# A change to a kernel

A Trainium2 kernel in Tile for eight cores. Each change is traced through the code before it is run; then its result is given, and at the end why.

## The inputs

From the reference program:

~~~python
kernel_name = 'mk_conv_preact_d2_conv_nchw512_6dc32e'
_drawn_inputs = setup_float32
def setup_float32(seed: int = 0):
    np.random.seed(seed)
    _w = jnp.asarray
    def _rec_inputs():
        import jax
        import jax.numpy as jnp
        _gk = jax.random.key(0)
        x = -9.26e-05 + 0.9999 * jax.random.normal(jax.random.fold_in(_gk, 1), (32, 512, 48, 48), jnp.float32)
        return x
    x = _rec_inputs()
    def _L0_conv_setup():
        import jax, jax.numpy as jnp
        import numpy as np
        K = 3
        M = 4
        key = jax.random.key(0)
        ks = jax.random.split(key, 10)
        N, C, H, W = (32, 512, 48, 48)
        Cm = C // M
        P = 512
        sc = 0.05
        x = jax.random.normal(ks[0], (N, C, H, W), jnp.float32)
        Wc = jax.random.normal(ks[1], (Cm, C), jnp.float32) * sc
        bc = jax.random.normal(ks[2], (Cm,), jnp.float32) * sc
        Wkk = jax.random.normal(ks[3], (K * K,), jnp.float32) * sc
        bkk = jax.random.normal(ks[4], (K * K,), jnp.float32) * sc
        Wck = jax.random.normal(ks[5], (Cm, 2), jnp.float32) * sc
        bck = jax.random.normal(ks[6], (Cm,), jnp.float32) * sc
        b_ad = jax.random.normal(ks[7], (Cm,), jnp.float32) * sc
        Wf = jax.random.normal(ks[8], (P, Cm), jnp.float32) * sc
        bf = jax.random.normal(ks[9], (P,), jnp.float32) * sc
        return {'x': x, 'Wc': Wc, 'bc': bc, 'Wkk': Wkk, 'bkk': bkk, 'Wck': Wck, 'bck': bck, 'b_ad': b_ad, 'Wf': Wf, 'bf': bf}
    _L0_conv_all = _L0_conv_setup()
    _L0_conv_in = {k: v for k, v in _L0_conv_all.items() if k in ('Wc', 'bc', 'Wkk', 'bkk', 'Wck', 'bck', 'b_ad', 'Wf', 'bf', )}
    del _L0_conv_all
    def _L1_conv_setup():
        import jax, jax.numpy as jnp
        import numpy as np
        key = jax.random.key(0)
        k1, k2 = jax.random.split(key)
        B, Cin, Cout, K, H, W = (32, 16, 16, 3, 256, 256)
        x = jax.random.normal(k1, (1, B * Cin, H, W), dtype=jnp.float32)
        kernels = jax.random.normal(k2, (B * Cout, Cin, K, K), dtype=jnp.float32)
        return {'x': x, 'kernels': kernels, 'batch_size': B}
    _L1_conv_all = _L1_conv_setup()
    _L1_conv_in = {k: v for k, v in _L1_conv_all.items() if k in ('kernels', )}
    del _L1_conv_all
    return {
        "x": x,
        "L0_conv_Wc": _L0_conv_in["Wc"],
        "L0_conv_bc": _L0_conv_in["bc"],
        "L0_conv_Wkk": _L0_conv_in["Wkk"],
        "L0_conv_bkk": _L0_conv_in["bkk"],
        "L0_conv_Wck": _L0_conv_in["Wck"],
        "L0_conv_bck": _L0_conv_in["bck"],
        "L0_conv_b_ad": _L0_conv_in["b_ad"],
        "L0_conv_Wf": _L0_conv_in["Wf"],
        "L0_conv_bf": _L0_conv_in["bf"],
        "L1_conv_kernels": _L1_conv_in["kernels"],
    }
def setup_float32(seed=0):
    import zlib
    import numpy as np
    out = dict(_drawn_inputs(seed))
    spreads = {}
    factors = {'L0_conv_bc': 8.0,
     'L0_conv_Wkk': 64.0,
     'L0_conv_bkk': 27.782,
     'L0_conv_b_ad': 44.279,
     'L0_conv_bf': 24.515}
    for name, (base, spread) in spreads.items():
        noise = np.random.default_rng([zlib.crc32(name.encode()), seed]).standard_normal(out[name].shape)
        drawn = base * np.exp(spread * noise) if base else spread * noise
        out[name] = jnp.asarray(drawn.astype(out[name].dtype))
    for name, factor in factors.items():
        out[name] = (out[name] * factor).astype(out[name].dtype)
    return out
def setup_inputs():
    return {k: jnp.asarray(v).astype(jnp.bfloat16) for k, v in setup_float32(0).items()}
~~~

## The kernel

This version passes the check below.

~~~python
import concourse.bass as bass
import concourse.tile as tile
from concourse import mybir
from concourse.libnrt import (
    PhysicalAddress,
    get_dma_mask_from_physical,
    logical_to_physical_core_id,
)
BF = mybir.dt.bfloat16
F32 = mybir.dt.float32
ALU = mybir.AluOpType
ACT = mybir.ActivationFunctionType
AX = mybir.AxisListType
ENG = mybir.EngineType
NS = 4
NB = 4
HW = 2304
CH = [(0, 10), (10, 10), (20, 10), (30, 10), (40, 8)]
TAPS = [(-1, -1), (-1, 0), (-1, 1), (0, -1), (0, 1), (1, -1), (1, 0), (1, 1), (0, 0)]
def pieces(s, b):
    if b > 1:
        return ((0, 3),)
    return ((0, 1), (1, 2), (2, 3))
def input_shard_spec():
    return {"x": (("core_a", "core_b", "hbm"), None, None, None)}
def _select(nc, t, pattern, conds, base_val):
    nc.gpsimd.memset(t, base_val)
    for base, mult, steps in conds:
        nc.gpsimd.affine_select(t, t, [[s, n] for s, n in zip(steps, pattern)], ALU.is_ge, 0.0, base=base,
                                channel_multiplier=mult)
def kernel(tc, ins, outs):
    nc = tc.nc
    out = outs[0]
    x = ins["x"]
    from contextlib import ExitStack
    with ExitStack() as es:
        wp = es.enter_context(tc.sbuf_pool(name="wts", bufs=1))
        xp = es.enter_context(tc.sbuf_pool(name="xp", bufs=1))
        sp = es.enter_context(tc.sbuf_pool(name="work", bufs=1))
        st = es.enter_context(tc.sbuf_pool(name="stat", bufs=2))
        rp = es.enter_context(tc.sbuf_pool(name="recv", bufs=1))
        su = es.enter_context(tc.sbuf_pool(name="setup", bufs=1))
        psA = psL = es.enter_context(tc.psum_pool(name="psA", bufs=6))
        psS = es.enter_context(tc.psum_pool(name="psS", bufs=2))
        slots = [[rp.tile([128, HW], BF, name=f"slot{c}_{i}") for i in range(2)] for c in range(1, 8)]
        _compute(tc, nc, ins, x, wp, xp, sp, st, su, psA, psL, psS, out, slots)
def _compute(tc, nc, ins, x, wp, xp, sp, st, su, psA, psL, psS, out, slots, exchange=True):
        X = [[xp.tile([128, HW], BF, name=f"X{s}_{b}") for b in range(NB)] for s in range(NS)]
        def load(s):
            for b in range(NB):
                nc.sync.dma_start(X[s][b][:], x[s, b * 128:(b + 1) * 128].rearrange("c h w -> c (h w)"))
        ones_f = wp.tile([128, 1], F32, name="ones_f")
        nc.vector.memset(ones_f[:], 1.0)
        warm = wp.tile([128, 1], F32, name="warm")
        nc.scalar.activation(warm[:], ones_f[:], ACT.Abs_reciprocal_sqrt)
        wc_sb = su.tile([128, 512], BF, name="wc_sb")
        for b in range(NB):
            for lo, hi in (((0, 768), (768, HW)) if b == 0 else ((0, HW),)):
                nc.sync.dma_start(X[0][b][:, lo:hi],
                                  x[0, b * 128:(b + 1) * 128].rearrange("c h w -> c (h w)")[:, lo:hi])
            if b == 1:
                nc.sync.dma_start(wc_sb[:], ins["L0_conv_Wc"][:, :])
        wf_sb = su.tile([128, 4, 128], BF, name="wf_sb")
        nc.sync.dma_start(wf_sb[:], ins["L0_conv_Wf"].rearrange("(b p) c -> p b c", p=128))
        C = su.tile([12, 9], BF, name="C")
        V = su.tile([12, 128], BF, name="V")
        R = wp.tile([12, 9, 128], BF, name="R")
        with tc.manual_schedule(engines={ENG.Pool}):
            identb = wp.tile([128, 128], BF, name="identb")
            G16 = wp.tile([128, 8, 16], F32, name="G16")
            _select(nc, identb[:], [128], [(0, 1, [-1]), (0, -1, [1])], 1.0)
            _select(nc, C[:], [9], [(-1, 1, [-1]), (1, -1, [1])], 1.0)
            nc.gpsimd.affine_select(C[:], C[:], [[0, 9]], ALU.is_ge, 1.0, base=10, channel_multiplier=-1)
            _select(nc, G16[:], [8, 16], [(0, 1, [-16, 0]), (15, -1, [16, 0])], 1.0 / 16.0)
        with nc.allow_non_contiguous_dma("the columns of Wck"):
            wck = ins["L0_conv_Wck"].rearrange("o j -> j o")
            for k in (0, 10):
                nc.sync.dma_start(V[k:k + 1, :], wck[0:1, :])
            nc.sync.dma_start(V[1:10, :], wck[1:2, :].broadcast_to([9, 128]))
        nc.sync.dma_start(V[11:12, :], ins["L0_conv_bck"][:].unsqueeze(0))
        nc.sync.dma_start(C[0:1, :], ins["L0_conv_Wkk"][:].unsqueeze(0))
        nc.sync.dma_start(C[10:11, :], ins["L0_conv_bkk"][:].unsqueeze(0))
        vr = wp.tile([6, 128], BF, name="vr")
        nc.sync.dma_start(vr[0:1, :], ins["L0_conv_bc"][:].unsqueeze(0))
        nc.sync.dma_start(vr[1:2, :], ins["L0_conv_b_ad"][:].unsqueeze(0))
        nc.sync.dma_start(vr[2:6, :], ins["L0_conv_bf"].rearrange("(b p) -> b p", p=128))
        k_sb = su.tile([128, 4, 144], BF, name="k_sb")
        nc.sync.dma_start(k_sb[:], ins["L1_conv_kernels"].rearrange("(b p) i k l -> p b (i k l)", p=128))
        for s in range(1, NS):
            load(s)
        eps = wp.tile([128, 1], F32, name="eps")
        nc.vector.memset(eps[:], 1e-5)
        ones_r = wp.tile([1, 16], BF, name="ones_r")
        nc.vector.memset(ones_r[:], 1.0)
        Gn = wp.tile([128, 128], F32, name="Gn")
        bd = wp.tile([128, 4, 16], BF, name="bd")
        bd2 = su.tile([128, 4, 16], BF, name="bd2")
        s64 = wp.tile([128, 64], BF, name="s64")
        hm = wp.tile([128, 2], F32, name="hm")
        with tc.manual_schedule(engines={ENG.Pool}):
            nc.gpsimd.tensor_scalar(bd2[:], G16[:, 4:8, :], 16.0, None, op0=ALU.mult)
            nc.gpsimd.tensor_scalar(bd[:], G16[:, 0:4, :], 16.0, None, op0=ALU.mult)
            nc.gpsimd.tensor_tensor(bd[:], bd[:], bd2[:], ALU.add)
            fpad = [wp.tile([128, 50, 50], BF, name=f"fpad{i}") for i in range(2)]
            nc.gpsimd.memset(fpad[0][:, 0:50:49, :], 0.0)
            nc.gpsimd.memset(fpad[0][:, 1:49, 0:50:49], 0.0)
            nc.gpsimd.tensor_tensor(s64[:], identb[:, 0:64], identb[:, 64:128], ALU.add)
            nc.gpsimd.tensor_scalar(Gn[:], G16[:].rearrange("p a b -> p (a b)"), 1.0 / 2304.0, None, op0=ALU.mult)
            _select(nc, hm[:], [2], [(0, 1, [-64]), (63, -1, [64])], 1.0)
            nc.gpsimd.tensor_tensor(R[:], C[:].unsqueeze(2).broadcast_to([12, 9, 128]),
                                    V[:].unsqueeze(1).broadcast_to([12, 9, 128]), ALU.mult)
            KE = su.tile([128, 4, 9, 4, 16], BF, name="KE")
            for b in range(NB):
                kv = k_sb[:, b, :].rearrange("p (i t) -> p t i", t=9)
                nc.gpsimd.tensor_copy(KE[:, b], kv.unsqueeze(2).broadcast_to([128, 9, 4, 16]))
            nc.gpsimd.memset(fpad[1][:, 0:50:49, :], 0.0)
            nc.gpsimd.memset(fpad[1][:, 1:49, 0:50:49], 0.0)
        gsT = [wp.tile([12, 128], BF, name=f"gsT{i}") for i in range(2)]
        for g in gsT:
            nc.vector.memset(g[:], 1.0)
        vf = wp.tile([128, 6], F32, name="vf")
        bc, bad, bf = vf[:, 0:1], vf[:, 1:2], vf[:, 2:6]
        WcT = wp.tile([128, 4, 128], BF, name="WcT")
        WfT = wp.tile([128, 4, 128], BF, name="WfT")
        L1W = wp.tile([128, 4, 9, 64], BF, name="L1W")
        ksum = su.tile([128, 4, 16], BF, name="ksum")
        kse = su.tile([128, 4, 4, 16], BF, name="kse")
        KS2 = wp.tile([128, 4, 2, 64], BF, name="KS2")
        def transposes(pool, tag, src):
            pt = pool.tile([128, 4, 128], BF, name="pt", tag=tag)
            for b in range(NB):
                nc.tensor.transpose(pt[:, b, :], src[:, b, :], identb[:])
            return pt
        def setup_v():
            pv = psS.tile([128, 6], BF, name="pv", tag="S")
            nc.tensor.transpose(pv[:], vr[:], identb[0:6, 0:6])
            nc.vector.tensor_copy(vf[:], pv[:])
        def keep_warm(n, pool=psA, tag="A"):
            pw = pool.tile([128, 512], F32, name="pw", tag=tag)
            for _ in range(n):
                nc.tensor.matmul(pw[:, 0:128], identb[:], identb[:], start=True, stop=True)
        bdv = bd[:].rearrange("p g i -> p (g i)")
        order = [(dy + 1) * 3 + dx + 1 for (dy, dx) in TAPS]
        pas = {}
        def setup_l1_mm(b):
            pa = psL.tile([128, 8, 64], F32, name="pa", tag="A")
            pc = psS.tile([128, 64], F32, name="pc", tag="S")
            kv = KE[:, b].rearrange("p t g i -> p t (g i)")
            for t in range(9):
                for a in range(2):
                    dst = pc[64 * a:64 * a + 64, :] if t == 8 else pa[64 * a:64 * a + 64, t, :]
                    nc.tensor.matmul(dst, kv[:, order[t], :], identb[:, 64 * a:64 * a + 64], start=True, stop=True,
                                     tile_position=(0, 64 * a))
            pas[b] = (pa, pc)
        def setup_l1_ev(b):
            pa, pc = pas[b]
            nc.vector.tensor_tensor(L1W[:, b, 8, :], pc[:], bdv, ALU.mult)
            nc.vector.tensor_tensor(L1W[:, b, 0:8, :], pa[:], bdv.unsqueeze(1).broadcast_to([128, 8, 64]), ALU.mult)
        def setup_ks_sum():
            with nc.allow_low_precision("the bias matmul takes bf16 tap sums"):
                nc.vector.reduce_sum(ksum[:].rearrange("p b i -> p (b i)"),
                                     k_sb[:].rearrange("p b (i t) -> p (b i) t", t=9), axis=AX.X)
            nc.gpsimd.tensor_copy(kse[:], ksum[:].unsqueeze(2).broadcast_to([128, 4, 4, 16]))
        def setup_ks():
            pk = psL.tile([128, 4, 64], F32, name="pk", tag="A")
            for b in range(NB):
                for a in range(2):
                    nc.tensor.matmul(pk[64 * a:64 * a + 64, b, :], kse[:, b].rearrange("p g i -> p (g i)"),
                                     identb[:, 64 * a:64 * a + 64], start=True, stop=True, tile_position=(0, 64 * a))
            pas["ks"] = pk
        def setup_ks_ev():
            pk = pas["ks"]
            for a in range(2):
                nc.vector.scalar_tensor_tensor(KS2[:, :, a, :], pk[:], hm[:, a:a + 1],
                                               bdv.unsqueeze(1).broadcast_to([128, 4, 64]), ALU.mult, ALU.mult)
        G16f = G16[:].rearrange("p a b -> p (a b)")
        class S:
            pass
        def first():
            c = S()
            c.sv = st.tile([128, 4, 12], F32, name="sv")
            nc.vector.memset(c.sv[:, 1:4, 2:3], 0.0)
            norm_tiles(c)
            ops = [[op for _, op in maxops(c, X[0][b], b)] for b in range(NB)]
            pms = []
            def square(b, k, lo, hi):
                jk = sp.tile([128, HW], BF, name="jk0", tag="xpad", bufs=4)
                nc.scalar.activation(jk[:, 0:hi - lo], X[0][b][:, lo:hi], ACT.Square, scale=1.0 / 48.0,
                                     accum_out=c.sv[:, b, 1 + k:2 + k])
            def sums(b):
                pm = psS.tile([128, 128], F32, name="pm0", tag="S")[:]
                for q in range(18):
                    nc.tensor.matmul(pm, identb[:], X[0][b][:, q * 128:(q + 1) * 128], start=q == 0, stop=q == 17)
                pms.append(pm)
            def f_mm(bs, chunks):
                for i in chunks:
                    r0, nr = CH[i]
                    for b in bs:
                        nc.tensor.matmul(c.pA[i][:], c.Wcs[:, b, :], X[0][b][:, r0 * 48:(r0 + nr) * 48],
                                         start=b == 0, stop=b == NB - 1)
            square(0, 0, 0, 768)
            square(0, 1, 768, HW)
            sums(0)
            ops[0][0]()
            ops[0][1]()
            square(1, 0, 0, HW)
            sums(1)
            ops[1][0]()
            mean(c, pms[0], 0)
            ops[0][2]()
            ops[0][3]()
            ops[1][1]()
            ops[0][4]()
            ops[1][2]()
            mean(c, pms[1], 1)
            ops[1][3]()
            ops[1][4]()
            pt = transposes(psA, "A", wc_sb[:].rearrange("p (b c) -> p b c", b=4))
            square(2, 0, 0, HW)
            norm_first(c, 0, 2)
            sums(2)
            ops[2][0]()
            norm_b(c, 0, 2, pt)
            mean(c, pms[2], 2)
            sums(3)
            mean(c, pms[3], 3)
            ops[2][1]()
            square(3, 0, 0, HW)
            c.pA = [psA.tile([128, CH[i][1], 48], F32, name="pA", tag="A") for i in range(4)]
            f_mm((0, 1), (0, 1))
            norm_first(c, 2, 3)
            f_mm((0, 1), (2, 3))
            ops[3][0]()
            pw = transposes(psS, "S", wf_sb[:])
            nc.scalar.copy(WfT[:], pw[:])
            norm_b(c, 2, 3, pt)
            norm_first(c, 3, 4)
            f_mm((2,), (0, 1, 2, 3))
            ops[2][2]()
            norm_b(c, 3, 4, pt)
            setup_v()
            ops[3][1]()
            ops[2][3]()
            ops[3][2]()
            ops[2][4]()
            ops[3][3]()
            ops[3][4]()
            norm_max(c)
            nc.scalar.copy(WcT[:], pt[:])
            f_mm((3,), (0, 1, 2, 3))
            fbias(0, c)
            fconv_ev(0, c, 0, c.pA[0])
            r0, nr = CH[1]
            nc.vector.tensor_scalar(fpad[0][:, 1 + r0:1 + r0 + nr, 1:49], c.pA[1][:], c.fb[:], 0.0, op0=ALU.add,
                                    op1=ALU.max)
            c.pA.append(psA.tile([128, CH[4][1], 48], F32, name="pA", tag="A"))
            f_mm((0, 1), (4,))
            keep_warm(5, psS, "S")
            pooled(0, c)
            f_mm((2, 3), (4,))
            dynw(0, c, 0)
            dynw(0, c, 1, nc.scalar)
            dynw(0, c, 2)
            keep_warm(6, psS, "S")
            for i in (2, 3, 4):
                fconv_ev(0, c, i, c.pA[i])
            return c
        def mean_mm(c, s, b, q0=0, q1=18):
            if b == 0 and q0 == 0:
                c.pm = psS.tile([128, 3, 128], F32, name="pm3", tag="S")
            for q in range(q0, q1):
                nc.tensor.matmul(c.pm[:, b, :], identb[:], X[s][b][:, q * 128:(q + 1) * 128], start=q == 0,
                                 stop=q == 17)
        def mean(c, pm, b):
            jk2 = sp.tile([128, 128], BF, name="jk2", tag="jk2")
            nc.vector.tensor_scalar(jk2[:], pm, 1.0 / 2304.0, 0.0, op0=ALU.mult, op1=ALU.add,
                                    accum_out=c.sv[:, b, 0:1])
        def maxops(c, xt, b):
            src = xt[:].rearrange("p (a r w) -> p a (r w)", a=3, r=16)
            mx = sp.tile([128, 3, 384], BF, name="mx", bufs=2)
            def first():
                nc.vector.tensor_tensor(mx[:], src[:, :, 0:384], src[:, :, 384:768], ALU.max)
            def half(n):
                return lambda: nc.vector.tensor_tensor(mx[:, :, 0:n], mx[:, :, 0:n], mx[:, :, n:2 * n], ALU.max)
            def last():
                nc.vector.tensor_reduce(c.sv[:, b, 3:12], mx[:, :, 0:48].rearrange("p a (c w) -> p a c w", c=3),
                                        axis=AX.X, op=ALU.max)
            return [(0.67, first), (0.4, half(192)), (0.3, half(96)), (0.2, half(48)), (0.25, last)]
        def stats_tasks(s):
            c = S()
            c.sv = st.tile([128, 4, 12], F32, name="sv")
            c.sx = st.tile([128, 1], F32, name="sx")
            dve, act = [], []
            for b in range(NB):
                xt = X[s][b]
                for k in range(2):
                    def square(xt=xt, b=b, k=k):
                        jk = sp.tile([128, 1152], BF, name="jk", tag="jk")
                        nc.scalar.activation(jk[:], xt[:, k * 1152:(k + 1) * 1152], ACT.Square, scale=1.0 / 48.0,
                                             accum_out=c.sv[:, b, 1 + k:2 + k])
                    act.append((1.1, square))
                if b == 3:
                    for acc, k in ((c.sv[:, 3, 0:1], 0), (c.sx[:], 1)):
                        def vtotal(xt=xt, acc=acc, k=k):
                            mx = sp.tile([128, 3, 384], BF, name="mx", bufs=2)
                            nc.vector.tensor_scalar(mx[:].rearrange("p a j -> p (a j)"),
                                                    xt[:, k * 1152:(k + 1) * 1152], 1.0 / 2304.0, 0.0, op0=ALU.mult,
                                                    op1=ALU.add, accum_out=acc)
                        if s == 1:
                            dve.append((1.3, vtotal))
                            continue
                        def total(xt=xt, acc=acc, k=k):
                            jk = sp.tile([128, 1152], BF, name="jk", tag="jk")
                            nc.scalar.activation(jk[:], xt[:, k * 1152:(k + 1) * 1152], ACT.Copy, scale=1.0 / 2304.0,
                                                 accum_out=acc)
                        act.append((1.1, total))
                box = []
                def start(xt=xt, b=b, box=box):
                    box.extend(op for _, op in maxops(c, xt, b))
                    box[0]()
                dve.append((0.67, start))
                for i, us in ((1, 0.4), (2, 0.3), (3, 0.2), (4, 0.25)):
                    dve.append((us, lambda i=i, box=box: box[i]()))
            return c, dve, act
        def norm_tiles(c):
            c.gm = st.tile([128, 4, 3], F32, name="gm")
            c.cv = st.tile([128, 4, 10], BF, name="cv")
            c.nv = st.tile([128, 4], F32, name="nv")
            c.rstd = st.tile([128, 4], F32, name="rstd")
            c.nmb = st.tile([128, 2, 4], BF, name="nmb")
            c.Wcs = st.tile([128, 4, 128], BF, name="Wcs")
        def norm_a(c, b0, b1):
            bs = slice(b0, b1)
            gm, nv = c.gm[:, bs], c.nv[:, bs]
            pg = psS.tile([128, b1 - b0, 3], F32, name="pg", tag="S")
            nc.tensor.matmul(pg[:], G16f, c.sv[:, bs, 0:3], start=True, stop=True)
            nc.vector.tensor_copy(gm, pg[:])
            nc.vector.tensor_tensor(nv, gm[:, :, 0], gm[:, :, 0], ALU.mult)
            nc.vector.tensor_tensor(gm[:, :, 1], gm[:, :, 1], gm[:, :, 2], ALU.add)
            nc.vector.tensor_tensor(c.cv[:, bs, 0], c.sv[:, bs, 0], gm[:, :, 0], ALU.subtract)
            nc.vector.tensor_tensor(nv, nv, gm[:, :, 1], ALU.subtract)
            nc.scalar.activation(c.rstd[:, bs], nv, ACT.Abs_reciprocal_sqrt, scale=-1.0, bias=eps[:])
            nc.vector.tensor_scalar(c.nmb[:, 0, bs], gm[:, :, 0], -1.0, None, op0=ALU.mult)
        def norm_first(c, b0, b1):
            pg = psS.tile([128, b1 - b0, 3], F32, name="pg", tag="S")
            nc.tensor.matmul(pg[:], G16f, c.sv[:, b0:b1, 0:3], start=True, stop=True)
            nc.vector.tensor_copy(c.gm[:, b0:b1], pg[:])
            be = st.tile([128, b1 - b0], F32, name="be")
            nc.vector.tensor_scalar(be[:], pg[:, :, 2], eps[:], None, op0=ALU.add)
            for b in range(b0, b1):
                gm, nv = c.gm[:, b], c.nv[:, b:b + 1]
                nc.vector.scalar_tensor_tensor(nv, gm[:, 0:1], gm[:, 0:1], gm[:, 1:2], ALU.mult, ALU.subtract)
                nc.scalar.activation(c.rstd[:, b:b + 1], nv, ACT.Abs_reciprocal_sqrt, scale=-1.0,
                                     bias=be[:, b - b0:b - b0 + 1])
            bs = slice(b0, b1)
            nc.vector.tensor_tensor(c.cv[:, bs, 0], c.sv[:, bs, 0], c.gm[:, bs, 0], ALU.subtract)
            nc.vector.tensor_scalar(c.nmb[:, 0, bs], c.gm[:, bs, 0], -1.0, None, op0=ALU.mult)
        def norm_b(c, b0, b1, W):
            for b in range(b0, b1):
                nc.vector.tensor_scalar(c.Wcs[:, b, :], W[:, b, :], c.rstd[:, b:b + 1], None, op0=ALU.mult)
            nc.vector.scalar_tensor_tensor(c.nmb[:, 1, b0:b1], c.gm[:, b0:b1, 0], -1.0, c.nmb[:, 0, b0:b1], ALU.mult,
                                           ALU.subtract)
        def norm_max(c):
            nc.vector.tensor_tensor(c.cv[:, :, 1:10], c.sv[:, :, 3:12], c.gm[:, :, 0:1].broadcast_to([128, 4, 9]),
                                    ALU.subtract)
        def norm(c):
            norm_tiles(c)
            norm_a(c, 0, NB)
            norm_max(c)
            norm_b(c, 0, NB, WcT)
        def fbias(s, c):
            pf = psS.tile([128, 1], F32, name="pf", tag="S")
            for b in range(NB):
                for k in range(2):
                    nc.tensor.matmul(pf[:], c.Wcs[:, b, :], c.nmb[:, k, b:b + 1], start=(b == 0 and k == 0),
                                     stop=(b == NB - 1 and k == 1))
            c.fb = st.tile([128, 1], F32, name="fb")
            nc.vector.tensor_tensor(c.fb[:], pf[:], bc, ALU.add)
        def pooled(s, c):
            gT = gsT[s % 2]
            pq = psS.tile([128, 132], F32, name="pq", tag="S")
            for b in range(NB):
                nc.tensor.matmul(pq[0:10, 0:128], c.cv[:, b, :], c.Wcs[:, b, :], start=b == 0, stop=False)
            nc.tensor.matmul(pq[0:10, 0:128], ones_r[0:1, 0:10], vr[0:1, :], start=False, stop=True)
            nc.scalar.activation(gT[0:10, :], pq[0:10, 0:128], ACT.Relu)
        def fconv_mm(s, c, ci):
            r0, nr = CH[ci]
            pA = psA.tile([128, nr, 48], F32, name="pA", tag="A")
            for b in range(NB):
                nc.tensor.matmul(pA[:], c.Wcs[:, b, :], X[s][b][:, r0 * 48:(r0 + nr) * 48], start=b == 0,
                                 stop=b == NB - 1)
            return pA
        def fconv_ev(s, c, ci, pA):
            r0, nr = CH[ci]
            nc.scalar.activation(fpad[s % 2][:, 1 + r0:1 + r0 + nr, 1:49], pA[:], ACT.Relu, bias=c.fb[:])
        def dynw(s, c, t, eng=None):
            if t == 0:
                c.dW = st.tile([128, 9, 128], BF, name="dW", tag="dW", bufs=1)
            pd = psL.tile([128, 3, 128], F32, name="pd", tag="A")
            nc.tensor.matmul(pd[:], gsT[s % 2][:], R[:, 3 * t:3 * t + 3, :], start=True, stop=True)
            if eng is nc.scalar:
                nc.scalar.activation(c.dW[:, 3 * t:3 * t + 3, :], pd[:], ACT.Relu)
            else:
                nc.vector.tensor_scalar(c.dW[:, 3 * t:3 * t + 3, :], pd[:], 0.0, None, op0=ALU.max)
        SQ = (((0, 20), (20, 10), (30, 10), (40, 8)), ((0, 20), (20, 20), (40, 8)), ((0, 20), (20, 28)),
              ((0, 20), (20, 28)))
        def f1(s, c, b, i):
            r0, nr = CH[i]
            pX = psL.tile([128, nr, 48], F32, name="pX", tag="A")
            nc.tensor.matmul(pX[:], WfT[:, b, :], c.y[:, r0:r0 + nr, :], start=True, stop=True)
            nc.vector.scalar_tensor_tensor(
                c.xpad[b][:, 1 + r0:1 + r0 + nr, 1:49], pX[:], bf[:, b:b + 1],
                X[s][b][:, r0 * 48:(r0 + nr) * 48].rearrange("p (r w) -> p r w", w=48),
                ALU.add, ALU.add, accum_out=c.s1[b][:, i:i + 1])
        def sq(s, c, b, j):
            r0, nr = SQ[b][j]
            jk = sp.tile([128, nr, 48], BF, name="jk3", tag="jk")
            nc.scalar.activation(jk[:], c.xpad[b][:, 1 + r0:1 + r0 + nr, 1:49], ACT.Square,
                                 accum_out=c.s1[b][:, 5 + j:6 + j])
        def dyn_mm(s, c, i, between):
            r0, nr = CH[i]
            fp = fpad[s % 2]
            pA = psA.tile([128, nr, 48], F32, name="pY", tag="A")
            for t in range(9):
                dy, dx = t // 3, t % 3
                nc.tensor.matmul(pA[:], c.dW[:, t, :], fp[:, r0 + dy:r0 + dy + nr, dx:dx + 48], start=t == 0,
                                 stop=t == 8)
                if t == 5:
                    between()
            nc.scalar.activation(c.y[:, r0:r0 + nr, :], pA[:], ACT.Identity, bias=bad)
        def norm1_a(s, c, b):
            s1 = c.s1[b]
            pg1 = psS.tile([128, 9], F32, name="pg1", tag="S")
            e = 5 + len(SQ[b])
            nc.tensor.matmul(pg1[:, 0:e], Gn[:], s1[:, 0:e], start=True, stop=True)
            m1 = st.tile([128, 2], F32, name="m1")
            nc.vector.reduce_sum(m1[:, 0:1], pg1[:, 0:5], axis=AX.X)
            nc.vector.reduce_sum(m1[:, 1:2], pg1[:, 5:e], axis=AX.X)
            nv1 = st.tile([128, 1], F32, name="nv1")
            nc.vector.scalar_tensor_tensor(nv1[:], m1[:, 0:1], m1[:, 0:1], m1[:, 1:2], ALU.mult, ALU.subtract)
            xpad = c.xpad[b]
            nc.scalar.activation(xpad[:, 0:50:49, :], m1[:, 0:1].unsqueeze(2).broadcast_to([128, 2, 50]), ACT.Copy)
            r1 = st.tile([128, 1], F32, name="r1")
            nc.scalar.activation(r1[:], nv1[:], ACT.Abs_reciprocal_sqrt, scale=-1.0, bias=eps[:])
            nc.scalar.activation(xpad[:, 1:49, 0:50:49], m1[:, 0:1].unsqueeze(2).broadcast_to([128, 48, 2]), ACT.Copy)
            c.n1[b] = (m1, r1)
        def norm1_b(s, c, b):
            m1, r1 = c.n1[b]
            KW = st.tile([128, 9, 64], BF, name="KW")
            nc.vector.tensor_scalar(KW[:, 0:8, :], L1W[:, b, 0:8, :], r1[:], None, op0=ALU.mult)
            nc.vector.scalar_tensor_tensor(KW[:, 8, :], L1W[:, b, 8, :], r1[:], s64[:], ALU.mult, ALU.add)
            nc.vector.scalar_tensor_tensor(m1[:, 0:1], m1[:, 0:1], -1.0, r1[:], ALU.mult, ALU.mult)
            mr = st.tile([128, 2], BF, name="mr")
            nc.vector.tensor_copy(mr[:, 0:1], m1[:, 0:1])
            nc.vector.tensor_tensor(mr[:, 1:2], m1[:, 0:1], mr[:, 0:1], ALU.subtract)
            c.kw[b] = (KW, mr)
        def conv1(s, c, b, hooks):
            xpad = c.xpad[b]
            KW, mr = c.kw[b]
            nb1 = st.tile([128, 2], F32, name="nb1")
            for k in range(3):
                pl = [psL.tile([128, 8, 48], F32, name=f"pl{a}", tag="A") for a in range(2)]
                for t, (dy, dx) in enumerate(TAPS):
                    for a in range(2):
                        for h in range(2):
                            r0 = (16 * k + 8 * h if len(pieces(s, b)) == 3 else 24 * h + 8 * k) + 1 + dy
                            nc.tensor.matmul(
                                pl[a][64 * h:64 * h + 64], KW[64 * a:64 * a + 64, t, :],
                                xpad[64 * a:64 * a + 64, r0:r0 + 8, 1 + dx:49 + dx],
                                start=t == 0, stop=t == 8, tile_position=(64 * a, 64 * h))
                if k == 0:
                    pbz = psS.tile([128, 2], F32, name="pbz", tag="S")
                    for a in range(2):
                        for h in range(2):
                            for j in range(2):
                                nc.tensor.matmul(pbz[64 * h:64 * h + 64, a:a + 1], KS2[:, b, a, :], mr[:, j:j + 1],
                                                 start=j == 0, stop=j == 1, tile_position=(0, 64 * h))
                    nc.vector.tensor_copy(nb1[:], pbz[:])
                for a in range(2):
                    p0, p1 = next(p for p in pieces(s, b) if p[0] <= k < p[1])
                    at = p0 * 768 + (a * (p1 - p0) + k - p0) * 384
                    o = X[s][b][:, at:at + 384].rearrange("p (r w) -> p r w", w=48)
                    if (a + k) % 2 == 0 and (b % 2 or k):
                        nc.vector.tensor_scalar(o, pl[a][:], nb1[:, a:a + 1], None, op0=ALU.add)
                    else:
                        nc.scalar.activation(o, pl[a][:], ACT.Identity, bias=nb1[:, a:a + 1])
                hooks[k]()
        class Background:
            def __init__(self):
                self.q = ([], [])
                self.owed = [0.0, 0.0]
            def fill(self, dve, act):
                self.q = (dve, act)
                self.owed = [0.0, 0.0]
            def __call__(self, *us):
                for i in range(2):
                    self.owed[i] += us[i]
                    while self.q[i] and self.owed[i] > 0:
                        t, op = self.q[i].pop(0)
                        self.owed[i] -= t
                        op()
        bg = Background()
        def f_chunk(s, c, i):
            p = fconv_mm(s, c, i)
            if i == 0:
                fbias(s, c)
            fconv_ev(s, c, i, p)
            if i == 1:
                pooled(s, c)
        with tc.manual_schedule(engines={ENG.PE, ENG.DVE, ENG.Activation, ENG.Pool}):
            c = first()
            setup_ks_sum()
            n, dve, act = stats_tasks(1)
            bg.fill(dve, act)
            for s in range(NS):
                c.y = sp.tile([128, 48, 48], BF, name="y", tag="y")
                c.xpad = [sp.tile([128, 50, 50], BF, name="xpad", tag="xpad", bufs=4) for b in range(NB)]
                c.s1 = [st.tile([128, 9], F32, name="s1", bufs=5) for b in range(NB)]
                c.n1, c.kw = {}, {}
                for i in range(5):
                    def behind(i=i):
                        if i >= 1:
                            for b in range(2):
                                f1(s, c, b, i - 1)
                        if s == 0 and i == 1:
                            setup_l1_mm(0)
                            setup_l1_ev(0)
                    dyn_mm(s, c, i, behind)
                    if i >= 2:
                        sq(s, c, 0, i - 2)
                    if i == 3:
                        sq(s, c, 1, 0)
                    if i < 4:
                        bg(0.8 if s else 1.0, (1.1, 1.1, 0.5 if s else 0, 0)[i])
                def fill(b, q0, q1):
                    if n:
                        mean_mm(n, s + 1, b, q0, q1)
                    else:
                        keep_warm(q1 - q0)
                fill(0, 0, 9)
                f1(s, c, 0, 4)
                sq(s, c, 0, 3)
                f1(s, c, 1, 4)
                f1(s, c, 2, 0)
                fill(0, 9, 18)
                fill(1, 0, 8)
                norm1_a(s, c, 0)
                sq(s, c, 1, 1)
                sq(s, c, 1, 2)
                if s == 0:
                    setup_l1_mm(1)
                    setup_ks()
                    fill(1, 8, 14)
                else:
                    fill(1, 8, 18)
                    if n:
                        fill(2, 0, 12)
                norm1_b(s, c, 0)
                f1(s, c, 2, 1)
                if s == 0:
                    setup_ks_ev()
                    setup_l1_ev(1)
                def h00():
                    f1(s, c, 2, 2)
                    f1(s, c, 2, 3)
                    norm1_a(s, c, 1)
                    sq(s, c, 2, 0)
                    if n and s:
                        mean_mm(n, s + 1, 2, 12, 18)
                def h01():
                    norm1_b(s, c, 1)
                    f1(s, c, 2, 4)
                    sq(s, c, 2, 1)
                    if s == 0:
                        bg(0.7, 1.1)
                def h02():
                    if s == 0:
                        setup_l1_mm(2)
                        setup_l1_ev(2)
                        bg(0.2, 0)
                    else:
                        f1(s, c, 3, 0)
                        f1(s, c, 3, 1)
                        if n:
                            for b in range(3):
                                mean(n, n.pm[:, b, :], b)
                    bg(0.6, 1.1)
                def h10():
                    if s == 0:
                        f1(s, c, 3, 0)
                        f1(s, c, 3, 1)
                        norm1_a(s, c, 2)
                        bg(0.6, 1.1)
                    else:
                        f1(s, c, 3, 2)
                        norm1_a(s, c, 2)
                        f1(s, c, 3, 3)
                        sq(s, c, 3, 0)
                        bg(0.6, 0)
                def h11():
                    norm1_b(s, c, 2)
                    if s == 0:
                        bg(0.7, 1.1)
                    else:
                        f1(s, c, 3, 4)
                        sq(s, c, 3, 1)
                        bg(0.4, 0)
                def h12():
                    if s == 0:
                        for i in range(2, 5):
                            f1(s, c, 3, i)
                        sq(s, c, 3, 0)
                        setup_l1_mm(3)
                        sq(s, c, 3, 1)
                        setup_l1_ev(3)
                        mean_mm(n, s + 1, 1, 14, 18)
                        bg(0.8, 0)
                    else:
                        bg(0.8, 1.1)
                def h20():
                    if s == 0:
                        mean_mm(n, s + 1, 2)
                        norm1_a(s, c, 3)
                        for b in range(3):
                            mean(n, n.pm[:, b, :], b)
                        bg(0.5, 0.6)
                    else:
                        norm1_a(s, c, 3)
                        bg(0.9, 1.1)
                def h21():
                    norm1_b(s, c, 3)
                    bg(0.9, 1.1)
                def h22():
                    bg(99, 99)
                    if n:
                        nc.vector.tensor_tensor(n.sv[:, 3, 0:1], n.sv[:, 3, 0:1], n.sx[:], ALU.add)
                def h30():
                    if n:
                        norm(n)
                        bg(0.7, 1.1)
                def h31():
                    if n:
                        f_chunk(s + 1, n, 0)
                        bg(0.4, 1.1)
                def h32():
                    if n:
                        f_chunk(s + 1, n, 1)
                        bg(0.4, 0.6)
                        f_chunk(s + 1, n, 2)
                        dynw(s + 1, n, 0)
                        bg(0.4, 0.6)
                        f_chunk(s + 1, n, 3)
                        dynw(s + 1, n, 1)
                        bg(0.4, 0.5)
                        f_chunk(s + 1, n, 4)
                        dynw(s + 1, n, 2)
                conv1(s, c, 0, (h00, h01, h02))
                conv1(s, c, 1, (h10, h11, h12))
                conv1(s, c, 2, (h20, h21, h22))
                if s + 2 < NS:
                    nn, dve, act = stats_tasks(s + 2)
                    bg.fill(dve, act)
                else:
                    nn = None
                    bg.fill([], [])
                conv1(s, c, 3, (h30, h31, h32))
                c, n = n, nn
        if not exchange:
            return
        def piece(t, p):
            return t[:, p[0] * 768:p[1] * 768]
        def store_slot(n, b, t, p):
            dst = out[n, b * 128:(b + 1) * 128].rearrange("c r w -> c (r w)")
            for lo, hi in (((0, 1152), (1152, 2304)) if p == (0, 3) else ((p[0] * 768, p[1] * 768),)):
                nc.sync.dma_start(dst[:, lo:hi], t[:, lo:hi])
        def store(n, b, t, p):
            dst = out[n, b * 128:(b + 1) * 128].rearrange("(a c) r w -> c a (r w)", a=2)
            for h in range(2):
                lo, m = (h * 1152, 1152) if p == (0, 3) else (p[0] * 768 + h * 384, 384)
                nc.sync.dma_start(dst[:, :, lo:lo + m],
                                  piece(t[64 * h:64 * h + 64], p).rearrange("p (a j) -> p a j", a=2))
        allslots = [t[:] for pair in slots for t in pair]
        with tc.collective(replica_groups=[list(range(8))], sems=44, shared_outs=allslots) as cc:
            credit = cc.sems[0:2]
            def arr(r, b, j):
                return cc.sems[2 + (r - 1) * 6 + (b % 2) * 3 + j]
            for arm in tc.SwitchCoreId([ENG.Pool, ENG.SP], n=512):
                rank = arm.logical % 8
                base = arm.logical - rank
                def addr(r):
                    phys = logical_to_physical_core_id(base + r, arm.node_id_4)
                    return PhysicalAddress.from_phys(phys, node_id=arm.node_id_4)
                me = addr(rank)
                if rank == 0:
                  with tc.manual_schedule(engines={ENG.Pool, ENG.SP}):
                    for i in range(NS * NB):
                        s, b = divmod(i, NB)
                        for j, p in enumerate(pieces(s, b)):
                            store(s, b, X[s][b], p)
                            for c in range(1, 8):
                                pa = addr(c)
                                slot = slots[c - 1][i % 2]
                                inc = bin(get_dma_mask_from_physical(pa.phys, me.phys)).count("1")
                                cc.wait_inc(arr(c, b, j), 4 * inc, acquire=[piece(slot[:], p)])
                                store_slot(c * NS + s, b, slot[:], p)
                                if i + 2 < NS * NB and j == len(pieces(s, b)) - 1:
                                    cc.remote_sem_update(credit[i % 2], pid=pa.pnc, routing_id=pa.rid,
                                                         dma_engine_mask=get_dma_mask_from_physical(me.phys, pa.phys),
                                                         release=[slot[:]])
                else:
                    z = addr(0)
                    mask = get_dma_mask_from_physical(me.phys, z.phys)
                    back = bin(get_dma_mask_from_physical(z.phys, me.phys)).count("1")
                    for i in range(NS * NB):
                        s, b = divmod(i, NB)
                        if i >= 2:
                            cc.wait_inc(credit[i % 2], back, block_collective=True)
                        for j, p in enumerate(pieces(s, b)):
                            n = (p[1] - p[0]) * 384
                            for a in range(2):
                                for h in range(2):
                                    to = slots[rank - 1][i % 2][64 * a:64 * a + 64, p[0] * 768 + h * n:][:, 0:n]
                                    at = X[s][b][64 * h:64 * h + 64, p[0] * 768 + a * n:][:, 0:n]
                                    cc.remote_dma(to, at, remote_sem=arr(rank, b, j), pid=z.pnc, routing_id=z.rid,
                                                  dma_engine_mask=mask)
~~~

## The check

Each version is built for the chip and then run in the instruction-level simulator with its race detector on. The run must end, and the outputs must be finite and agree with the reference within bounds. A version can fail by a data race, a semaphore race, a deadlock, NaN or inf, wrong values, a read of memory that it has not written, or a refusal by the build. The simulator fills memory that was never written with NaN and refuses most reads of bytes that still belong to an earlier tile. Tile gives a tile its slot at its first write; tiles of one tag take their slots in the order in which the code first writes them, while other ready work may be reordered; a deadlock over slots is found when the kernel is built.

## Change 1, to the kernel above

~~~diff
--- before.py
+++ after.py
@@ -231,14 +231,13 @@
             norm_first(c, 2, 3)
             f_mm((0, 1), (2, 3))
             ops[3][0]()
+            norm_b(c, 2, 3, pt)
+            norm_first(c, 3, 4)
             pw = transposes(psS, "S", wf_sb[:])
             nc.scalar.copy(WfT[:], pw[:])
-            norm_b(c, 2, 3, pt)
-            norm_first(c, 3, 4)
             f_mm((2,), (0, 1, 2, 3))
             ops[2][2]()
             norm_b(c, 3, 4, pt)
-            setup_v()
             ops[3][1]()
             ops[2][3]()
             ops[3][2]()
@@ -248,6 +247,7 @@
             norm_max(c)
             nc.scalar.copy(WcT[:], pt[:])
             f_mm((3,), (0, 1, 2, 3))
+            setup_v()
             fbias(0, c)
             fconv_ev(0, c, 0, c.pA[0])
             r0, nr = CH[1]
@@ -261,7 +261,7 @@
             dynw(0, c, 0)
             dynw(0, c, 1, nc.scalar)
             dynw(0, c, 2)
-            keep_warm(6, psS, "S")
+            keep_warm(3, psS, "S")
             for i in (2, 3, 4):
                 fconv_ev(0, c, i, c.pA[i])
             return c
@@ -401,7 +401,8 @@
             if eng is nc.scalar:
                 nc.scalar.activation(c.dW[:, 3 * t:3 * t + 3, :], pd[:], ACT.Relu)
             else:
-                nc.vector.tensor_scalar(c.dW[:, 3 * t:3 * t + 3, :], pd[:], 0.0, None, op0=ALU.max)
+                for lo, hi in (((0, 1), (1, 3)) if s == 0 and t == 0 else ((0, 3),)):
+                    nc.vector.tensor_scalar(c.dW[:, 3 * t + lo:3 * t + hi, :], pd[:, lo:hi, :], 0.0, None, op0=ALU.max)
         SQ = (((0, 20), (20, 10), (30, 10), (40, 8)), ((0, 20), (20, 20), (40, 8)), ((0, 20), (20, 28)),
               ((0, 20), (20, 28)))
         def f1(s, c, b, i):
@@ -520,7 +521,7 @@
                 for i in range(5):
                     def behind(i=i):
                         if i >= 1:
-                            for b in range(2):
+                            for b in range(2 if s else 1):
                                 f1(s, c, b, i - 1)
                         if s == 0 and i == 1:
                             setup_l1_mm(0)
@@ -528,7 +529,7 @@
                     dyn_mm(s, c, i, behind)
                     if i >= 2:
                         sq(s, c, 0, i - 2)
-                    if i == 3:
+                    if i == 3 and s:
                         sq(s, c, 1, 0)
                     if i < 4:
                         bg(0.8 if s else 1.0, (1.1, 1.1, 0.5 if s else 0, 0)[i])
@@ -537,42 +538,68 @@
                         mean_mm(n, s + 1, b, q0, q1)
                     else:
                         keep_warm(q1 - q0)
-                fill(0, 0, 9)
+                if s == 0:
+                    f1(s, c, 1, 0)
+                    fill(0, 0, 6)
+                else:
+                    fill(0, 0, 9)
                 f1(s, c, 0, 4)
                 sq(s, c, 0, 3)
-                f1(s, c, 1, 4)
-                f1(s, c, 2, 0)
-                fill(0, 9, 18)
-                fill(1, 0, 8)
+                if s == 0:
+                    f1(s, c, 1, 1)
+                    f1(s, c, 1, 2)
+                    fill(0, 6, 18)
+                else:
+                    f1(s, c, 1, 4)
+                    f1(s, c, 2, 0)
+                    fill(0, 9, 18)
+                    fill(1, 0, 8)
                 norm1_a(s, c, 0)
-                sq(s, c, 1, 1)
-                sq(s, c, 1, 2)
+                if s == 0:
+                    sq(s, c, 1, 0)
+                else:
+                    sq(s, c, 1, 1)
+                    sq(s, c, 1, 2)
                 if s == 0:
                     setup_l1_mm(1)
                     setup_ks()
-                    fill(1, 8, 14)
+                    fill(1, 0, 14)
                 else:
                     fill(1, 8, 18)
                     if n:
                         fill(2, 0, 12)
                 norm1_b(s, c, 0)
-                f1(s, c, 2, 1)
                 if s == 0:
+                    f1(s, c, 1, 3)
+                    f1(s, c, 1, 4)
                     setup_ks_ev()
-                    setup_l1_ev(1)
+                    sq(s, c, 1, 1)
+                    sq(s, c, 1, 2)
+                else:
+                    f1(s, c, 2, 1)
                 def h00():
+                    if s == 0:
+                        f1(s, c, 2, 0)
+                        setup_l1_ev(1)
+                        f1(s, c, 2, 1)
+                        norm1_a(s, c, 1)
+                        return
                     f1(s, c, 2, 2)
                     f1(s, c, 2, 3)
                     norm1_a(s, c, 1)
                     sq(s, c, 2, 0)
-                    if n and s:
+                    if n:
                         mean_mm(n, s + 1, 2, 12, 18)
                 def h01():
                     norm1_b(s, c, 1)
+                    if s == 0:
+                        f1(s, c, 2, 2)
+                        f1(s, c, 2, 3)
+                        sq(s, c, 2, 0)
                     f1(s, c, 2, 4)
                     sq(s, c, 2, 1)
                     if s == 0:
-                        bg(0.7, 1.1)
+                        bg(0.4, 1.1)
                 def h02():
                     if s == 0:
                         setup_l1_mm(2)
~~~

### Trace

Step 1. The hunks in order.
- `first()`: `norm_b(c, 2, 3, pt)` and `norm_first(c, 3, 4)` move ahead of the `pw` transposes. This touches `Wcs`, `nmb`, `gm`, `rstd` and the tag "S" order pg, pw.
- `first()`: `setup_v()` moves from after `norm_b(c, 3, 4, pt)` to just before `fbias`. This touches `pv` (tag "S") and `vf`.
- `keep_warm(6, ...)` becomes 3 matmuls into one "S" tile.
- `dynw`: for s = 0, t = 0 the evacuation is split into `pd[:, 0:1]` and `pd[:, 1:3]`.
- `behind`: for s = 0 only block 0 gets `f1`. `sq(s, c, 1, 0)` in the loop is skipped for s = 0.
- After the loop, for s = 0: the fills become 6, 12 and 14 matmuls, block 1's `f1` and `sq` are spread out, and `f1(2, 0)` and `f1(2, 1)` leave this region.
- `setup_l1_ev(1)` moves from before `conv1(s, c, 0, ...)` into hook `h00`.
- `h00`, `h01`: the s = 0 work is rearranged, and `bg(0.7, 1.1)` becomes `bg(0.4, 1.1)`.

Step 2. The norm reorder. Does `norm_first(c, 3, 4)` read statistics before they exist? It reads `c.sv[:, 3, 0:3]`. Column 0 comes from `mean(c, pms[3], 3)`, column 1 from `square(3, 0, 0, HW)`, and column 2 from `nc.vector.memset(c.sv[:, 1:4, 2:3], 0.0)`. All three stand above. `norm_b(c, 2, 3, pt)` needs `rstd[2]`, issued in `norm_first(c, 2, 3)`. The "S" tiles are then pg(2,3), pg(3,4), pw, and each earlier one is read by DVE without needing a later tile. No wait points forward here.

Step 3. `setup_v` later. Who reads `vf` first? `fbias` reads `bc` in `nc.vector.tensor_tensor(c.fb[:], pf[:], bc, ALU.add)`, and `setup_v()` is now the line above `fbias(0, c)`. Nothing between the old place and the new one names `bc`, `bad` or `bf`. `pv` is evacuated at once by `nc.vector.tensor_copy(vf[:], pv[:])`, so its slot is free soon after.

Step 4. The `dynw` split. The pieces cover `dW` entries 0 and 1..2 from `pd` entries 0 and 1..2, so all three are written. Shapes are [128, 1, 128] and [128, 2, 128] with one PSUM input each, which VectorE may read. The shorter `keep_warm` writes a tile that nobody reads.

Step 5. Coverage of block 1 for s = 0. `norm1_a(0, c, 1)` reads `s1[:, 0:8]`, since `SQ[1]` has three entries.
- `f1` chunk 0 comes before `fill(0, 0, 6)`; chunks 1 and 2 come before `fill(0, 6, 18)`; chunks 3 and 4 come after `norm1_b(s, c, 0)`.
- `sq(1, 0)` reads rows 0..19, which are chunks 0 and 1, already issued. `sq(1, 1)` reads rows 20..39 and `sq(1, 2)` rows 40..47, both after chunk 4.
- `norm1_a(s, c, 1)` is in `h00`, after all eight columns.

Block 2 gets chunks 0 and 1 in `h00`, then 2, 3 and 4 in `h01`. `sq(2, 0)` needs rows 0..19 and `sq(2, 1)` rows 20..47, and each follows its chunks. `norm1_a(s, c, 2)` waits until `h10`. Data coverage is complete.

Step 6. Mean sums for n at s = 0. `fill(0, 0, 6)` then `fill(0, 6, 18)` give q = 0..17 of block 0. `fill(1, 0, 14)` and `mean_mm(n, s + 1, 1, 14, 18)` in `h12` give block 1. `h20` does block 2 whole. The start and stop flags fall at 0 and 17 each time. The `pm3` tile is made only at b = 0, q0 = 0, hence once.

Step 7. The tag "S" ledger for s = 0, with `bufs=2`. The question is whether moving `setup_l1_ev(1)` keeps too many "S" tiles alive.
- `fill(0, 0, 6)` first writes `pm3`: slot x. Its readers are `mean(n, n.pm[:, b, :], b)`, which for s = 0 stand only in `h20`, a hook of block 2. Slot x is held through all of block 0's convolution.
- `norm1_a(s, c, 0)` writes `pg1`: slot y. The two `reduce_sum` lines read it in the same function, so y comes free.
- `setup_l1_mm(1)` writes `pc` with `pool.tile`-style tag "S" (`pc = psS.tile([128, 64], F32, name="pc", tag="S")`): slot y. Its only reader is `nc.vector.tensor_tensor(L1W[:, b, 8, :], pc[:], bdv, ALU.mult)` in `setup_l1_ev(1)`.
- `setup_ks()` uses tag "A" for `pk`, so it takes no "S" slot.
- `norm1_b(s, c, 0)`, the two `f1` calls, `setup_ks_ev()` and the two `sq` calls use "A" or no PSUM. `pc` is still unread.
- `conv1(s, c, 0, ...)` at k = 0 makes `pbz = psS.tile([128, 2], F32, name="pbz", tag="S")` and PE writes it before `hooks[k]()`. Both slots are taken: x by `pm3`, y by `pc`.

Step 8. Can `pc` be released without `pbz`? The whole region is under `tc.manual_schedule(engines={ENG.PE, ENG.DVE, ENG.Activation, ENG.Pool})`, so DVE keeps code order. On DVE, `nc.vector.tensor_copy(nb1[:], pbz[:])` stands in k = 0 ahead of `h00`, and `setup_l1_ev(1)` stands inside `h00`.

The cycle is therefore:
- PE's first `pbz` matmul waits for `pc` to release slot y;
- that release waits for the DVE multiply in `h00`;
- that multiply is behind the `nb1` copy in DVE order;
- the copy waits for the `pbz` matmuls.

The other possible release, `pm3`, needs `h20`, still later on DVE, and also PE matmuls behind `pbz`. Neither slot can come free. Before the change, `setup_l1_ev(1)` stood ahead of `conv1`, so y was free for `pbz`.

Step 9. The other placements. `setup_l1_mm(2)` with `setup_l1_ev(2)` in `h02`, and the block 3 pair in `h12`, keep mm and ev in one hook with no "S" tile first written between them. Block 0's pair runs in `behind` before `pm3` exists. For s >= 1 the branches keep the old sequence; in `h00` the early return leaves `if n:` equal to the old `if n and s:`. The "A" tag around block 0 holds `pa(1)` plus `pl0`, `pl1` and one `pX`, within six.

Step 10. Weighing. Reads, shapes and accumulation ranges hold up. The slot cycle of steps 7 and 8 does not depend on timing: with two "S" banks, `pm3` and `pc` both outlive the point where `pbz` must be written, and DVE order is fixed. The forecast is a deadlock over PSUM slots, found when the kernel is built, at `pbz` of sample 0, block 0.

Verdict before the run: it deadlocks (chance of passing: 3 in 100).

### Result

The version deadlocked.

~~~text
concourse.bass_interp.DeadlockException: Deadlock detected!
Tile pbz_770 (needed by I-771, InstMatmult from kernel.py::477) is waiting for a slot of tag 'S' of pool 'psS' (bufs=2); all of that tag's slots are held by pc_670, pm3_626.
If the tiles on a line above must be live at the same time, raise bufs= for their tag or give some of them another tag.
Core 0, ins I-772, InstMatmult from kernel.py::477 deadlocked waiting for instruction I-771, InstMatmult from kernel.py::477 to start in instruction I-772
Core 0, ins I-773, InstMatmult from kernel.py::477 deadlocked waiting for instruction I-772, InstMatmult from kernel.py::477 to start in instruction I-773
Core 0, ins I-777, InstMatmult from kernel.py::477 deadlocked waiting for instruction I-772, InstMatmult from kernels/tile_own_b
~~~

## Trying a fix

Steps 7 and 8 found it: the held tiles pc_670 and pm3_626 are their slots y and x, and pbz_770 (I-771) is the starved tile. Only the `pc` multiply must precede `conv1(s, c, 0, ...)`; `pa`, on tag "A", may stay deferred in `h00`.

~~~diff
--- before.py
+++ after.py
@@ -153,8 +153,11 @@
                                      tile_position=(0, 64 * a))
             pas[b] = (pa, pc)
-        def setup_l1_ev(b):
+        def setup_l1_ev(b, center=True, rest=True):
             pa, pc = pas[b]
-            nc.vector.tensor_tensor(L1W[:, b, 8, :], pc[:], bdv, ALU.mult)
-            nc.vector.tensor_tensor(L1W[:, b, 0:8, :], pa[:], bdv.unsqueeze(1).broadcast_to([128, 8, 64]), ALU.mult)
+            if center:
+                nc.vector.tensor_tensor(L1W[:, b, 8, :], pc[:], bdv, ALU.mult)
+            if rest:
+                nc.vector.tensor_tensor(L1W[:, b, 0:8, :], pa[:], bdv.unsqueeze(1).broadcast_to([128, 8, 64]),
+                                        ALU.mult)
         def setup_ks_sum():
             with nc.allow_low_precision("the bias matmul takes bf16 tap sums"):
@@ -574,4 +577,5 @@
                     f1(s, c, 1, 4)
                     setup_ks_ev()
+                    setup_l1_ev(1, rest=False)
                     sq(s, c, 1, 1)
                     sq(s, c, 1, 2)
@@ -581,5 +585,5 @@
                     if s == 0:
                         f1(s, c, 2, 0)
-                        setup_l1_ev(1)
+                        setup_l1_ev(1, center=False)
                         f1(s, c, 2, 1)
                         norm1_a(s, c, 1)
~~~

DVE now reads `pc` before the `nb1` copy, so `pbz` gets its slot while `pm3` keeps the other. Tag "A" may fill its six banks with `pa`, `pk`, two `pX` and two `pl`, but `pk` and both `pX` are released earlier on DVE than `f1(s, c, 2, 0)`. Both parts of `L1W` precede `norm1_b(s, c, 1)`. The remaining risk is a later fault that the build stop hid. Chance of passing: 93 in 100.

The patched version passed the check.

The run confirms that the whole check passes, in the simulator and not on a chip. The patch cures the fault: DVE reads `pc` before the wait on `pbz`. It gives up deferring the `L1W[:, b, 8, :]` multiply; the larger one stays in `h00`. "Only the `pc` multiply must precede `conv1(s, c, 0, ...)`" is too strict: it need only stand ahead of the `nb1` copy on DVE. No hunk was tested alone.

## Why change 1 failed

When all slots of a tag are held, a new tile gets one only after the last use of some holder, and at least one such last use must not depend on the new tile, through data or through the code order of an engine whose order is fixed. Here the reads of both holders, `pc` and `pm3`, stood on DVE behind the `nb1` copy, which reads `pbz`. The slot rule comes from the message, the order from `tc.manual_schedule` and the code. Before the change, `setup_l1_ev(1)` stood ahead of `conv1(s, c, 0, ...)`, so the slot was free at `pbz`.

On a chip. The build stops while the instructions are being ordered, so no program exists and nothing reaches a chip.

The trace in hindsight. The forecast was right, and steps 7 and 8 decided it. The fill counts of step 6 and the coverage of block 1 in step 5 hold when recounted. Step 9 counts too few tiles on tag "A": ahead of `h00`, `pk` and a second `pX` can be live too, which makes six in all and leaves no bank spare. Its conclusion stands, because the releases of `pk` and both `pX` do not wait for a later tile of the tag.

The first result confirms the slot doubt only, since the build stopped there. The patched version keeps the `first()` reorder, the later `setup_v()`, the split `dynw` and the new order of blocks 1 and 2, and it passes, so these work together in the simulator. Its pass also covers the tag "A" use with `pa` still held into `h00`.

To carry over. When the last use of a tile moves later, list the tiles of its tag that are still in use at each first write in between. Where they fill all of the tag's slots, check that at least one of them can have its last use without the waiting tile, following both the data and the code order of every engine whose order is fixed.
